# First full kernel: two pre-norm graph layers (adjacency mix, then masked 8-head attention with an output LayerNorm) over 128 graphs, software-pipelined in fp32 under a manual schedule

A Trainium2 kernel in Tile, reviewed for correctness before it was run.

## The reference

~~~python
import numpy as np
import jax
import jax.numpy as jnp
def _softmax(x, axis=-1):
    return jax.nn.softmax(x, axis=axis)
def _gelu(x):
    return jax.nn.gelu(x, approximate=True)
def _silu(x):
    return jax.nn.silu(x)
def _sigmoid(x):
    return jax.nn.sigmoid(x)
def _layernorm(x, axis=-1, eps=1e-5):
    m = jnp.mean(x, axis=axis, keepdims=True)
    v = jnp.var(x, axis=axis, keepdims=True)
    return (x - m) / jnp.sqrt(v + eps)
def _scatter_add(tgt, idx, src, axis=0):
    return tgt.at[idx].add(src)
def _segment_sum(src, seg, n):
    return jax.ops.segment_sum(src, seg, n)
kernel_name = 'mk_adj_preln_d2_adj_512_4bbcff'
def setup_inputs(seed: int = 0):
    np.random.seed(seed)
    _w = jnp.asarray
    def _rec_inputs():
        import jax
        import jax.numpy as jnp
        _gk = jax.random.key(seed)
        x = -0.0003929 + 0.9999 * jax.random.normal(jax.random.fold_in(_gk, 1), (128, 128, 512), jnp.float32)
        _w = (1.0 + jnp.arange(128, dtype=jnp.float32)) ** -0.5
        _w = _w / _w.mean()
        _pij = jnp.clip(0.0625 * _w[:, None] * _w[None, :], 0.0, 1.0)
        _a = jax.random.uniform(jax.random.fold_in(_gk, 2), (128, 128)) < _pij
        _a = jnp.logical_or(_a, jnp.eye(128, dtype=bool))
        _af = _a.astype(jnp.float32)
        _af = _af * jax.random.uniform(jax.random.fold_in(_gk, 3), (128, 128), jnp.float32, 0.05, 1)
        adj = _af
        return x, adj
    x, adj = _rec_inputs()
    def _L0_gnn_setup():
        import jax, jax.numpy as jnp
        import numpy as np
        B, N, D, O = (8, 4096, 512, 512)
        key = jax.random.key(seed)
        k1, k2, k3, k4 = jax.random.split(key, 4)
        x = jax.random.normal(k1, (B, N, D), dtype=jnp.float32)
        adj = jax.random.uniform(k2, (N, N), dtype=jnp.float32)
        weight = jax.random.normal(k3, (D, O), dtype=jnp.float32) * 0.02
        bias = jax.random.normal(k4, (O,), dtype=jnp.float32) * 0.02
        return {'x': x, 'adj': adj, 'weight': weight, 'bias': bias}
    _L0_gnn_all = _L0_gnn_setup()
    _L0_gnn_in = {k: v for k, v in _L0_gnn_all.items() if k in ('weight', 'bias', )}
    del _L0_gnn_all
    def _L1_gnn_setup():
        import jax, jax.numpy as jnp
        import numpy as np
        B, N, D, H = (16, 1025, 512, 8)
        LN_EPS = 1e-05
        def _make_mask(key, n):
            n_proto = n - 1
            adj = jax.random.bernoulli(key, 0.03, (n_proto, n_proto)).astype(jnp.float32)
            adj = jnp.clip(adj + adj.T + jnp.eye(n_proto, dtype=jnp.float32), 0.0, 1.0)
            mask = jnp.zeros((n, n), dtype=jnp.float32)
            mask = mask.at[0, :].set(1.0).at[:, 0].set(1.0)
            mask = mask.at[1:, 1:].set(adj)
            return mask
        key = jax.random.key(seed)
        ks = jax.random.split(key, 7)
        s = 1.0 / np.sqrt(D)
        return {'x': jax.random.normal(ks[0], (B, N, D), dtype=jnp.float32), 'w_qkv': jax.random.uniform(ks[1], (D, 3 * D), dtype=jnp.float32, minval=-s, maxval=s), 'w_proj': jax.random.uniform(ks[2], (D, D), dtype=jnp.float32, minval=-s, maxval=s), 'b_proj': jnp.zeros((D,), dtype=jnp.float32), 'ln_gamma': jnp.ones((D,), dtype=jnp.float32), 'ln_beta': jnp.zeros((D,), dtype=jnp.float32), 'attn_mask': _make_mask(ks[3], N)}
    _L1_gnn_all = _L1_gnn_setup()
    _L1_gnn_in = {k: v for k, v in _L1_gnn_all.items() if k in ('w_qkv', 'w_proj', 'b_proj', 'ln_gamma', 'ln_beta', )}
    del _L1_gnn_all
    return {
        "x": x,
        "adj": adj,
        "L0_gnn_weight": _L0_gnn_in["weight"],
        "L0_gnn_bias": _L0_gnn_in["bias"],
        "L1_gnn_w_qkv": _L1_gnn_in["w_qkv"],
        "L1_gnn_w_proj": _L1_gnn_in["w_proj"],
        "L1_gnn_b_proj": _L1_gnn_in["b_proj"],
        "L1_gnn_ln_gamma": _L1_gnn_in["ln_gamma"],
        "L1_gnn_ln_beta": _L1_gnn_in["ln_beta"],
    }
def reference(x, adj, L0_gnn_weight, L0_gnn_bias, L1_gnn_w_qkv, L1_gnn_w_proj, L1_gnn_b_proj, L1_gnn_ln_gamma, L1_gnn_ln_beta):
    import jax
    import jax.numpy as jnp
    def _L0_gnn_ref(x, adj, weight, bias):
        import jax, jax.numpy as jnp
        import numpy as np
        B, N, D, O = (8, 4096, 512, 512)
        y = jnp.einsum('nm,bmd->bnd', adj, x)
        out = jnp.einsum('bnd,do->bno', y, weight) + bias
        return out
    def _L1_gnn_ref(x, w_qkv, w_proj, b_proj, ln_gamma, ln_beta, attn_mask):
        import jax, jax.numpy as jnp
        import numpy as np
        B, N, D, H = (16, 1025, 512, 8)
        LN_EPS = 1e-05
        def _make_mask(key, n):
            n_proto = n - 1
            adj = jax.random.bernoulli(key, 0.03, (n_proto, n_proto)).astype(jnp.float32)
            adj = jnp.clip(adj + adj.T + jnp.eye(n_proto, dtype=jnp.float32), 0.0, 1.0)
            mask = jnp.zeros((n, n), dtype=jnp.float32)
            mask = mask.at[0, :].set(1.0).at[:, 0].set(1.0)
            mask = mask.at[1:, 1:].set(adj)
            return mask
        b, n, d = x.shape
        hd = d // H
        scale = hd ** (-0.5)
        qkv = (x @ w_qkv).reshape(b, n, 3, H, hd).transpose(2, 0, 3, 1, 4)
        q, k, v = (qkv[0], qkv[1], qkv[2])
        attn = jnp.einsum('bhnd,bhmd->bhnm', q, k) * scale
        attn = jnp.where(attn_mask[None, None] == 0, -jnp.inf, attn)
        attn = jax.nn.softmax(attn, axis=-1)
        o = jnp.einsum('bhnm,bhmd->bhnd', attn, v).transpose(0, 2, 1, 3).reshape(b, n, d)
        o = o @ w_proj + b_proj
        mu = jnp.mean(o, axis=-1, keepdims=True)
        var = jnp.mean(jnp.square(o - mu), axis=-1, keepdims=True)
        ln = (o - mu) * jax.lax.rsqrt(var + LN_EPS) * ln_gamma + ln_beta
        return o + ln
    h = jnp.maximum(_layernorm(x, axis=-1), 0.0)
    x = x + _L0_gnn_ref(h, adj, L0_gnn_weight, L0_gnn_bias)
    h = jnp.maximum(_layernorm(x, axis=-1), 0.0)
    x = x + _L1_gnn_ref(h, L1_gnn_w_qkv, L1_gnn_w_proj, L1_gnn_b_proj, L1_gnn_ln_gamma, L1_gnn_ln_beta, adj)
    return x
~~~

## The kernel

A first version; none has passed the check yet.

The kernel computes both residual layers in one pass over 128 graphs of 128 nodes, one graph per partition-full tile, with all weights resident in SBUF and all arithmetic in fp32. A hand-ordered software pipeline interleaves the stages of about fourteen neighbouring graphs, so that in full steps TensorE has independent matmuls between dependent stages. Q and K are projected for four graphs at a time to fill the 512-column moving operand, and head pairs use the two 64-row halves of the array. The inverse standard deviation is a power on GpSimd, so ScalarE needs only Relu, Exp and copies.

~~~python
from contextlib import ExitStack
import concourse.bass as bass
import concourse.tile as tile
from concourse import mybir
from concourse.masks import make_identity
from concourse._compat import with_exitstack
F32 = mybir.dt.float32
AF = mybir.ActivationFunctionType
ALU = mybir.AluOpType
AX = mybir.AxisListType
P = 128
EPS = 1e-5
MASKED = 1e30
@with_exitstack
def kernel_body(
    ctx: ExitStack,
    tc: tile.TileContext,
    x: bass.AP,
    adj: bass.AP,
    w0: bass.AP,
    b0: bass.AP,
    w_qkv: bass.AP,
    w_proj: bass.AP,
    b_proj: bass.AP,
    gamma: bass.AP,
    beta: bass.AP,
    out: bass.AP,
):
    nc = tc.nc
    B, N, D = x.shape
    H = 8
    HD = D // H
    C = D // P
    G = 4
    assert N == P and HD * 2 == P and B % G == 0
    scale = HD ** -0.5
    const = ctx.enter_context(tc.tile_pool(name="const", bufs=1))
    work = ctx.enter_context(tc.tile_pool(name="work", bufs=2))
    stat = ctx.enter_context(tc.tile_pool(name="stat", bufs=4))
    psum = ctx.enter_context(tc.tile_pool(name="psum", bufs=4, space=bass.MemoryType.PSUM))
    ctx.enter_context(tc.manual_schedule())
    X, H0, YT, X1, H1, H1T, QKT, V, S, PT, OT, RS = ({} for _ in range(12))
    def mm_psum(name):
        return psum.tile([P, 512], F32, tag="mm", name=name)
    def load(i):
        X[i] = work.tile([P, D], F32, name="x", bufs=6)
        nc.sync.dma_start(out=X[i], in_=x[i])
    LOAD = 14
    for i in range(2):
        load(i)
    ident = const.tile([P, P], F32)
    make_identity(nc, ident)
    minus_half = const.tile([P, 1], F32)
    nc.vector.memset(minus_half, -0.5)
    adj_sb = const.tile([P, P], F32)
    nc.sync.dma_start(out=adj_sb, in_=adj)
    b0_b = const.tile([P, D], F32)
    nc.sync.dma_start(out=b0_b, in_=b0.partition_broadcast(P))
    w0_sb = const.tile([P, C, D], F32)
    nc.sync.dma_start(out=w0_sb, in_=w0.rearrange("(c p) o -> p c o", p=P))
    wqkv_sb = const.tile([P, C, 3 * D], F32)
    wp_sb = const.tile([P, C, D], F32)
    bp_b = const.tile([P, D], F32)
    gamma_b = const.tile([P, D], F32)
    beta_b = const.tile([P, D], F32)
    def load_layer1():
        nc.sync.dma_start(out=wqkv_sb, in_=w_qkv.rearrange("(c p) o -> p c o", p=P))
        nc.sync.dma_start(out=wp_sb, in_=w_proj.rearrange("(c p) o -> p c o", p=P))
        for t, src in ((bp_b, b_proj), (gamma_b, gamma), (beta_b, beta)):
            nc.sync.dma_start(out=t, in_=src.partition_broadcast(P))
    adjT = const.tile([P, P], F32)
    pa = mm_psum("pa")
    nc.tensor.transpose(pa[:, :P], adj_sb, ident)
    nc.scalar.copy(adjT, pa[:, :P])
    maskb = const.tile([P, P], F32)
    edge = const.tile([P, P], F32)
    some = const.tile([P, 1], F32)
    nc.vector.tensor_scalar(edge, adj_sb, 0.0, None, op0=ALU.not_equal)
    nc.vector.tensor_reduce(some, edge, AX.X, ALU.max)
    nc.vector.reciprocal(some, some)
    nc.vector.tensor_scalar(some, some, 0.0, None, op0=ALU.mult)
    nc.vector.tensor_scalar(edge, edge, 1.0, MASKED, op0=ALU.subtract, op1=ALU.mult)
    nc.vector.tensor_scalar(maskb, edge, some, None, op0=ALU.add)
    def rstd_of(src):
        st = stat.tile([P, nc.vector.BN_STATS_DIM], F32, name="st")
        nc.vector.bn_stats(st, src)
        mv = stat.tile([P, nc.vector.BN_AGGR_DIM], F32, name="mv")
        nc.vector.bn_aggr(mv, st)
        ve = stat.tile([P, 1], F32, name="ve")
        nc.vector.tensor_scalar(ve, mv[:, 1:2], EPS, None, op0=ALU.add)
        rs = stat.tile([P, 1], F32, name="rs")
        nc.gpsimd.tensor_tensor(rs, ve, minus_half, op=ALU.pow)
        return mv[:, 0:1], rs
    def relu_norm(dst, src):
        mean, rs = rstd_of(src)
        shift = stat.tile([P, 1], F32, name="shift")
        nc.vector.tensor_scalar(shift, mean, rs, -1.0, op0=ALU.mult, op1=ALU.mult)
        nc.scalar.activation(dst, src, AF.Relu, bias=shift, scale=rs)
    def norm0(i):
        H0[i] = work.tile([P, D], F32, name="h0", bufs=3)
        relu_norm(H0[i], X[i])
        nc.gpsimd.tensor_tensor(X[i], X[i], b0_b, op=ALU.add)
    def mix(i):
        p = mm_psum("pmix")
        for c in range(C):
            nc.tensor.matmul(p[:, c * P:(c + 1) * P], lhsT=H0[i][:, c * P:(c + 1) * P], rhs=adjT,
                             start=True, stop=True)
        YT[i] = work.tile([P, C, P], F32, name="yT")
        nc.scalar.copy(YT[i].rearrange("p c n -> p (c n)"), p)
        del H0[i]
    def layer0(i):
        p = mm_psum("pl0")
        for c in range(C):
            nc.tensor.matmul(p, lhsT=YT[i][:, c, :], rhs=w0_sb[:, c, :], start=(c == 0), stop=(c == C - 1))
        X1[i] = work.tile([P, D], F32, name="x1", bufs=12)
        nc.vector.tensor_tensor(X1[i], p, X[i], op=ALU.add)
        H1[i] = work.tile([P, D], F32, name="h1")
        relu_norm(H1[i], X1[i])
        nc.gpsimd.tensor_tensor(X1[i], X1[i], beta_b, op=ALU.add)
        del X[i], YT[i]
    def flip(i):
        g, j = divmod(i, G)
        if j == 0:
            H1T[g] = work.tile([P, C, G, P], F32, name="h1T")
        p = mm_psum("pflip")
        for c in range(C):
            nc.tensor.transpose(p[:, c * P:(c + 1) * P], H1[i][:, c * P:(c + 1) * P], ident)
        nc.scalar.copy(H1T[g][:, :, j, :], p.rearrange("p (c n) -> p c n", c=C))
        del H1[i]
    def qk(g, m):
        if m == 0:
            QKT[g] = work.tile([P, 2 * C, G, P], F32, name="qkT")
        p = mm_psum("pqk")
        for c in range(C):
            nc.tensor.matmul(p, lhsT=wqkv_sb[:, c, m * P:(m + 1) * P],
                             rhs=H1T[g][:, c, :, :].rearrange("p b n -> p (b n)"),
                             start=(c == 0), stop=(c == C - 1))
        nc.scalar.copy(QKT[g][:, m, :, :].rearrange("p b n -> p (b n)"), p)
    def values(i):
        g, j = divmod(i, G)
        p = mm_psum("pv")
        for c in range(C):
            nc.tensor.matmul(p, lhsT=H1T[g][:, c, j, :], rhs=wqkv_sb[:, c, 2 * D:], start=(c == 0),
                             stop=(c == C - 1))
        V[i] = work.tile([P, D], F32, name="v", bufs=6)
        nc.scalar.copy(V[i], p)
    def scores(i):
        g, j = divmod(i, G)
        ps = [psum.tile([P, C, P], F32, tag="at", name=f"ps{e}") for e in range(2)]
        for c in range(C):
            for e in range(2):
                r = slice(e * HD, (e + 1) * HD)
                nc.tensor.matmul(ps[e][:, c, :], lhsT=QKT[g][r, c, j, :], rhs=QKT[g][r, C + c, j, :],
                                 start=True, stop=True)
        s = S[i] = work.tile([P, 2 * C, P], F32, name="s")
        m4 = maskb.unsqueeze(1).to_broadcast([P, C, P])
        for e in range(2):
            nc.vector.tensor_tensor(s[:, e * C:(e + 1) * C, :], ps[e], m4, op=ALU.add)
    def softmax(i):
        s = S[i]
        mx = stat.tile([P, H], F32, name="mx")
        nc.vector.tensor_reduce(mx, s, AX.X, ALU.max)
        nc.vector.tensor_tensor(s, s, mx.unsqueeze(2).to_broadcast([P, H, P]), op=ALU.subtract)
        nc.scalar.activation(s, s, AF.Exp, scale=scale)
        sm = stat.tile([P, H], F32, name="sm")
        nc.vector.tensor_reduce(sm, s, AX.X, ALU.add)
        nc.vector.reciprocal(sm, sm)
        nc.gpsimd.tensor_tensor(s, s, sm.unsqueeze(2).to_broadcast([P, H, P]), op=ALU.mult)
    def flip_probs(i):
        PT[i] = work.tile([P, 2 * C, P], F32, name="pT")
        for e in range(2):
            p = psum.tile([P, C, P], F32, tag="at", name=f"pp{e}")
            for c in range(C):
                nc.tensor.transpose(p[:, c, :], S[i][:, e * C + c, :], ident)
            nc.scalar.copy(PT[i][:, e * C:(e + 1) * C, :], p)
        del S[i]
    def attend(i):
        p = psum.tile([P, C, P], F32, tag="at", name="po")
        for c in range(C):
            for e in range(2):
                h = (2 * c + e) * HD
                nc.tensor.matmul(p[e * HD:(e + 1) * HD, c, :], lhsT=V[i][:, h:h + HD],
                                 rhs=PT[i][:, e * C + c, :], start=True, stop=True)
        OT[i] = work.tile([P, C, P], F32, name="oT")
        nc.scalar.copy(OT[i], p)
        del V[i], PT[i]
    def project(i):
        p = mm_psum("pp")
        for c in range(C):
            nc.tensor.matmul(p, lhsT=OT[i][:, c, :], rhs=wp_sb[:, c, :], start=(c == 0), stop=(c == C - 1))
        o = work.tile([P, D], F32, name="o")
        nc.vector.tensor_tensor(o, p, bp_b, op=ALU.add)
        mean, rs = rstd_of(o)
        t = work.tile([P, D], F32, name="t", bufs=3)
        nc.vector.scalar_tensor_tensor(t, o, mean, gamma_b, op0=ALU.subtract, op1=ALU.mult)
        nc.gpsimd.tensor_tensor(o, o, X1[i], op=ALU.add)
        nc.vector.scalar_tensor_tensor(t, t, rs, o, op0=ALU.mult, op1=ALU.add)
        nc.sync.dma_start(out=out[i], in_=t)
        del OT[i], X1[i]
    def at(f, i, *a):
        if 0 <= i < B:
            f(i, *a)
    for i in range(2 - LOAD, B):
        g, j = divmod(i, G)
        if i > 2 - LOAD:
            at(load, i + LOAD - 1)
        if i == 4 - LOAD:
            load_layer1()
        at(scores, i)
        at(flip, i + 8)
        at(softmax, i)
        if 0 <= g + 1 < B // G:
            for m in range(2):
                qk(g + 1, 2 * j + m)
        at(norm0, i + 12)
        at(values, i + 4)
        at(flip_probs, i)
        at(layer0, i + 9)
        at(attend, i)
        at(mix, i + 10)
        at(project, i)
_INS = ["x", "adj", "L0_gnn_weight", "L0_gnn_bias", "L1_gnn_w_qkv", "L1_gnn_w_proj", "L1_gnn_b_proj",
        "L1_gnn_ln_gamma", "L1_gnn_ln_beta"]
_OUTS = [((128, 128, 512), "float32")]
def kernel(**inputs):
    import numpy as _np
    import concourse.bacc as _bacc
    import concourse.tile as _tile
    from concourse import mybir as _mybir
    from concourse.bass_utils import run_bass_kernel_spmd as _run
    nc = _bacc.Bacc("TRN2", target_bir_lowering=False, num_devices=1)
    arrays, args = {}, []
    for name in _INS:
        a = _np.ascontiguousarray(inputs[name])
        arrays[f"in_{name}_dram"] = a
        args.append(nc.dram_tensor(f"in_{name}_dram", a.shape, _mybir.dt.from_np(a.dtype), kind="ExternalInput").ap())
    for i, (shape, dtype) in enumerate(_OUTS):
        dt = _mybir.dt.from_np(_np.dtype(dtype))
        args.append(nc.dram_tensor(f"out_{i}_dram", shape, dt, kind="ExternalOutput").ap())
    with _tile.TileContext(nc) as tc:
        kernel_body(tc, *args)
    r = _run(nc, [arrays], core_ids=[0])
    got = tuple(r.results[0][f"out_{i}_dram"] for i in range(len(_OUTS)))
    return got[0]
~~~

## The check

The check is the build for the chip, then a run in the instruction-level simulator with its race detector on. The run must end, and the outputs must be finite and agree with the reference within bounds. The ways it can end:

A. it passes
B. a data race: two accesses to the same memory (SBUF, PSUM or DRAM) that nothing orders, a PSUM bank conflict among them
C. a semaphore race: a wait that different increments can meet, or an increment or clear that is not ordered with a wait and can change what the wait sees
D. deadlock or hang: instructions wait on each other for ever, whether the build finds the cycle, the simulator stops, or the run times out
E. NaN or inf turns up in an output or on the way
F. wrong values: finite, but they differ from the reference by more than the check allows
G. a read of memory that was never written or still holds another tile's data, or an access out of bounds
H. the build refuses the kernel: no space, an operand or instruction that the hardware rules do not allow, or a check of the builder such as low-precision accumulation
I. the chip stops the program with an error

## The review, before the run

**Order and slots.** Step `i` runs from -12 to 127. Each reused slot was checked against the last use of its previous tile.
- `x`, 6 slots: `load(i+13)` takes the slot of graph i+7, whose last reader `layer0(i+7)` ran in step i-2.
- `h0`, 3 slots: graphs i+10 to i+12 are live, and graph i+9 was mixed in step i-1.
- `x1`, 12 slots: graphs i to i+9 are live, which is ten.
- `v`, 6 slots: graphs i to i+4 are live, which is five.
- `h1` and `yT`, 2 slots each: the consumer precedes the next producer within a step.
- `h1T`, 2 slots: group g+2 starts at step 4g. Group g was last read by `qk(g,7)` and `values(4g+3)` in step 4g-1.
- `qkT`, 2 slots: group g+1 starts at step 4g. Group g-1 was last read by `scores(4g-1)`.

Every slot wait therefore points backwards in program order. In-order queues cannot close a cycle, including the sync queue that carries both loads and stores. `H1T` and `QKT` entries are never deleted, but Tile derives releases from a tile's accessors.

**Start of the pipeline.** `load_layer1()` runs at step -10. `beta_b` is first read by `layer0(0)` at step -9 and `wqkv_sb` at step -4. The flips of group 0 occupy steps -8 to -5, so `qk(0, ·)` sees all four graphs.

**PSUM.** Tags `mm` and `at` have four one-bank buffers each, exactly eight banks. Every accumulation group closes before another opens in its bank. In `scores`, the row tiles at partitions 0 and 64 write separate banks, `ps[0]` and `ps[1]`. This matters because the Trainium skill's PSUM page reports a collision when different row tiles write one bank and quadrant. In `attend`, the two column tiles share a bank but use disjoint quadrants, which is allowed. GpSimd operands are all in SBUF, and no VectorE instruction takes two PSUM inputs.

**SBUF.** Constants take about 50.5 KiB, `work` 140 KiB and `stat` under 1 KiB. The total of about 191.5 KiB is below the roughly 208 KiB that the skill's SBUF page calls usable.

**Layouts.**
- `mix` yields `y` transposed, from `H0` as stationary and `adjT` as moving operand, and `layer0` contracts it with `w0_sb`.
- Column block `m` of Q or K holds heads 2c and 2c+1, and slice `r` selects head 2c+e.
- `S` and `PT` use index `e * C + c`. `attend` takes `h = (2 * c + e) * HD` and writes partitions `e * HD`, so the feature order matches `wp_sb`.
- The final sum has `b0` folded into `X`, `beta` folded into `X1`, and `t * rs + o`. This equals x + o + ln.

**Uninitialised reads.** `s`, `pT`, `h1T` and `qkT` are written in parts, but all parts precede the first read. All eight blocks of the `attend` bank are written before its copy.

**Numerics.** `maskb` is 0 or -1e30. The adjacency always has a nonzero diagonal, so `some` is 1 and contributes 0, with no inf. After max subtraction and the 0.125 scale, masked entries are near -1.25e29 and Exp gives 0. The row sum is at least 1. `bn_stats` reads 512 elements and gives the population variance, as the reference does. Relu(x·rs − mean·rs) is the reference's norm followed by max.

**Races.** Tile inserts the semaphores. The in-place updates (`X += b0_b`, `X1 += beta_b`, softmax on `s`) act on tracked tiles after their readers. Each `out[i]` is written once.

**Least trusted place.** `nc.gpsimd.tensor_tensor(rs, ve, minus_half, op=ALU.pow)` relies on GpSimd accepting a two-tensor power, which no line here proves. Next are the `tc.manual_schedule()` context and the positional `tensor_reduce(mx, s, AX.X, ALU.max)`. All three would fail at build. The logic itself shows no fault.

A 72%, B 4%, C 1%, D 5%, E 2%, F 4%, G 2%, H 9%, I 1%

Forecast: A

## The result

The version passed the check.

## Why

The pass is one run of one version. No earlier try or run with a part left out is shown. The orders and numbers below are read from the code, and each slip is not run.

**Slots along the pipeline.** The buffer `h0`, with `bufs=3`, has no spare slot; neither have `h1T` and `qkT`, counted below. In step i, `at(norm0, i + 12)` stands before `at(mix, i + 10)`, so graphs i+10, i+11 and i+12 need a tile at once. The slot being taken is that of graph i+9, which was mixed in step i-1.

With `bufs=2`, the waiter would be the Relu of `norm0(i+12)`. The holder would be graph i+10, whose reader `mix(i+10)` comes later in the step. By step 0, `attend` stands before that `mix` on TensorE and needs ScalarE copies from `flip_probs`. If the manual schedule keeps each queue in the order of the code, those copies queue behind the waiting Relu, which closes a cycle (not run).

The other counts have room or are met exactly:
- `x` holds graphs i+9 to i+13, five of six slots.
- `x1` holds ten of twelve, and `v` five of six.
- `h1T` group g+2 begins in step 4g, and the last reads of group g, `qk(g, 7)` and `values(4g+3)`, fall in step 4g-1.
- `qkT` group g+1 begins in step 4g, and `scores(4g-1)` was the last reader of group g-1.

**PSUM rotation.** Each full step uses five `at` tiles over four slots and seven `mm` tiles over four. Only `ps[0]` and `ps[1]` are open together. Every other tile is copied out or added from in the lines right after its matmuls, so each slot wait is for an earlier reader. The two tags of four one-bank tiles fill the eight banks exactly.

**Row and column tiles.** In `scores`, slice `r` gives row tiles at partitions 0 and 64, and each writes its own bank. One shared bank would have put two row tiles on the same bank and quadrant. In `attend`, the two halves write disjoint quadrants. Where four blocks share a bank, every block is a single matmul or transpose, so a later clear of the written-bits loses no partial sum.

**In-place updates.** `nc.gpsimd.tensor_tensor(X[i], X[i], b0_b, op=ALU.add)` follows `relu_norm(H0[i], X[i])`, and the `beta_b` add follows `relu_norm(H1[i], X1[i])`. Tile orders each write after those reads, and `layer0` and `project` after the write. With the `b0_b` add placed first, the norm would see a nonzero bias and the values would differ from the reference (not run). `ln_beta` is all zeros in these inputs, so the same slip with `beta_b` would not show in this check.

**Mask.** `edge` becomes 0 or -1e30, and `some` becomes 0 because every diagonal entry is nonzero. Masked scores are absorbed into -1e30, and Exp gives 0 for them. An infinite `MASKED` would make 0 times inf, a NaN, at every real edge. The mask uses `adj_sb` with queries on partitions, while `mix` uses `adjT`. The matrix is not symmetric, so swapping the two would give wrong values.

**Head order.** Head 2c+e sits at index `e * C + c` in `S` and `PT`. `h = (2 * c + e) * HD` and the output rows `e * HD` bring it back to feature order before `wp_sb`. Taking `V` by the `S` index instead would mix heads.

**What the pass settles and leaves.** The build accepted the GpSimd `ALU.pow`, the positional `tensor_reduce` arguments and `tc.manual_schedule()`. It does not show how much margin the bounds left, or which spare slots are needed. It also does not exercise `b_proj`, `ln_gamma` and `ln_beta`, which are zeros, ones and zeros in these inputs; their handling rests on the reading alone.

## On a chip

The pass says nothing about speed, and it does not show that GpSimd's power or ScalarE's Exp rounds the same way on silicon. The Trainium skill's page "ScalarE: Activation LUTs" reports measured Exp errors of up to 165 ULP on trn2 for inputs in [1,2), while the inputs here are at most 0, and nothing shown tells whether the simulator models that table. For the GpSimd power, nothing shown gives an accuracy.

## The review in hindsight

The forecast was right. The step that carried the deadlock question was counting the live graphs of the pipeline buffers against their slots, with the order inside a step taken into account. That count includes `h0`, which has no spare slot. The algebra of the folded biases and the head order closed the question of wrong values.

One flaw is real: "Each reused slot was checked against the last use of its previous tile" is followed by only eight tags. The slots of `s`, `pT`, `oT`, `o`, `t`, the `stat` tiles and the two PSUM tags were not counted for reuse, yet the review concludes that "Every slot wait therefore points backwards". The conclusion holds, since those tiles are consumed within their own step, and each PSUM tile in the lines right after its matmuls, but it was not shown.

"All three would fail at build" was also stated without proof, since an accepted operation can still compute something else.

## What to carry to other kernels

In a hand-ordered pipeline, count live tiles per tag at the moment of the new tile's first write, using the order of stages inside one step. Where no slot is spare and the last readers of all the tiles that hold the tag's slots stand later in the code than that write, check whether each of those readers waits, through any queue, on work behind the write; if all do, the kernel deadlocks. When two row tiles of the PE array run side by side, give each its own PSUM bank; column tiles may share a bank if their quadrants are disjoint. Where a bias is folded into a residual in place, check that every reader of the unbiased value comes first.
